# A change to a kernel

A Trainium2 kernel in raw Bass. Each change is traced through the code before it is run; then its result is given, and at the end why.

## The inputs

The reference program's inputs, by name, type and shape:

~~~text
x: float32 [8, 64, 512]
ctx_1024: float32 [8, 256, 256]
L0_xattn_Wq: float32 [512, 2048]
L0_xattn_Wk: float32 [256, 2048]
L0_xattn_Wv: float32 [256, 2048]
L0_xattn_Wo: float32 [2048, 512]
L0_xattn_gq: float32 [128]
L0_xattn_gk: float32 [128]
L0_attn_q_w: float32 [2048, 512]
L0_attn_q_b: float32 [2048]
L0_attn_k_w: float32 [2048, 512]
L0_attn_k_b: float32 [2048]
L0_attn_v_w: float32 [2048, 512]
L0_attn_v_b: float32 [2048]
L0_attn_a_w: float32 [16, 512]
L0_attn_a_b: float32 [16]
L0_attn_b_w: float32 [16, 512]
L0_attn_b_b: float32 [16]
L0_attn_og_w: float32 [2048, 512]
L0_attn_o_w: float32 [512, 2048]
L0_attn_o_b: float32 [512]
L0_ffn_gate_w: float32 [32, 512]
L0_ffn_w1: float32 [32, 512, 352]
L0_ffn_w2: float32 [32, 352, 512]
L0_ffn_w3: float32 [32, 512, 352]
L0_ffn_sw1: float32 [512, 704]
L0_ffn_sw2: float32 [704, 512]
L0_ffn_sw3: float32 [512, 704]
~~~

## The kernel

This version passes the check below. Parts that the changes do not touch are left out, as marked.

~~~python
from contextlib import ExitStack
import concourse.bass as bass
from concourse import mybir
ALU = mybir.AluOpType
ACT = mybir.ActivationFunctionType
AX = mybir.AxisListType
F32 = mybir.dt.float32
F32R = mybir.dt.float32r
I32 = mybir.dt.int32
P = 128
LN_EPS = 1e-5
RMS_EPS = 1e-5
L2_EPS = 1e-12
TOP_K = 6
def perceiver_block(nc, x_in, ctx_in, ctxT_in, Wq, Wk, WkT, Wv, Wo, gq, gk,
# ... lines 16 to 29 left out
    RSD = float(P) ** -0.5
    stack = ExitStack()
    with stack:
        def sem(name):
            return stack.enter_context(nc.semaphore(name))
        def sbuf(where, name, shape, dt=F32):
            return where.enter_context(nc.sbuf_tensor(name, shape, dt))
# ... lines 37 to 132 left out
        E = gwT.shape[1]
# ... lines 134 to 138 left out
        MI = E + T * TOP_K // P
        ML = MI + 5
        moe = ExitStack()
# ... lines 142 to 149 left out
        take = sbuf(moe, "take", [P, 2], I32)
        give = sbuf(moe, "give", [P, 2], I32)
        gw_h = sbuf(moe, "gw_h", [P, DC, E], F32R)
        gw_l = sbuf(moe, "gw_l", [P, DC, E], F32R)
        gateT = sbuf(moe, "gateT", [E, T])
        gate = sbuf(moe, "gate", [P, TT, E])
# ... lines 156 to 158 left out
        top_f = sbuf(moe, "top_f", [P, TT, 8])
        hots = sbuf(moe, "hots", [P, 2, TT * TOP_K * E])
        hot = hots[:, 0, :].rearrange("p (t k n) -> p t k n", t=TT, k=TOP_K)
        hotp = hots[:, 1, :].rearrange("p (t k n) -> p t k n", t=TT, k=TOP_K)
        home = hots[:, :, 0:T]
        iota_t = sbuf(moe, "iota_t", [P, T])
        chosen = sbuf(moe, "chosen", [P, TT, E])
        before = sbuf(moe, "before", [P, TT + 1, E])
        chosen4 = sbuf(moe, "chosen4", [P, E, CT])
        pos = sbuf(moe, "pos", [P, TT, E])
        slot_f = sbuf(moe, "slot_f", [P, TT, TOP_K])
        slot_i = sbuf(moe, "slot_i", [P, 3, TT * TOP_K], I32)
        slot_rm = sbuf(moe, "slot_rm", [P, 2, TT * TOP_K])
        iota_e = sbuf(moe, "iota_e", [P, P])
        strict = sbuf(moe, "strict", [P, P])
        part = sbuf(moe, "part", [P, 3])
        part_i = sbuf(moe, "part_i", [P, 3], I32)
        tok_1 = sbuf(moe, "tok_1", [P, TT])
        spare = sbuf(moe, "spare", [P, 1])
        tl_f = sbuf(moe, "tl_f", [P, 2, ML])
        tl = sbuf(moe, "tl", [P, ML], I32)
        wl = sbuf(moe, "wl", [P, ML])
        valid_B = sbuf(moe, "valid_B", [P, P])
        below = sbuf(moe, "below", [P, E])
# ... lines 183 to 192 stand in the diff
        W2 = FC * D
        SEATS = TT * TOP_K * P
        w2_and_lists = sbuf(moe, "w2_and_lists", [P, 2 * W2 + TT * TOP_K * (P + 2 * ML)])
        w2_raw = w2_and_lists[:, 0:4 * W2].rearrange("p (w c d) -> p w c d", w=4, c=FC)
        seat = w2_and_lists[:, 2 * W2:2 * W2 + SEATS].rearrange("p (q n) -> p q n", n=P)
        item = w2_and_lists[:, 2 * W2 + SEATS:].rearrange("p (q a n) -> p q a n", a=2, n=ML)
        y_back = [xn_c, w2_and_lists[:, 4 * W2:4 * W2 + TT * D].rearrange("p (t d) -> p t d", t=TT)]
        moe.close()
        xn_dram = nc.dram_tensor("xn_scratch", [T + P, D], F32)
        y_dram = [nc.dram_tensor(f"y_scratch{k}", [T + P, D], F32) for k in range(2)]
        rk_dram = nc.dram_tensor("rk_scratch", [H, NKV], F32)
        consts = sem("consts")
        x_in_s, ctx_in_s, g_in_s = sem("x_in"), sem("ctx_in_s"), sem("g_in")
        ctxT_arrived = [sem(f"ctxT_arrived{g}") for g in range(4)]
        wk_arrived = [sem(f"wk_arrived{g}") for g in range(4)]
        dve_step = sem("dve_step")
        xn_ready, xT_ps, xT_hi_s, xT_ready = sem("xn_ready"), sem("xT_ps"), sem("xT_hi_s"), sem("xT_ready")
        cT_hi_s, cT_ready, wk_hi_s, wk_ready = sem("cT_hi_s"), sem("cT_ready"), sem("wk_hi_s"), sem("wk_ready")
        k_ps, sqk_ready, sqk_free = sem("k_ps"), sem("sqk_ready"), sem("sqk_free")
        rkT_ready, scratch_io = sem("rkT_ready"), sem("scratch_io")
        small_ps, small_dve, small_hi, small_lo, small_act = (
            sem("small_ps"), sem("small_dve"), sem("small_hi"), sem("small_lo"), sem("small_act"))
        PS_RKT, PS_BETAT, PS_BETA, PS_LOGITST, PS_LOGITS, PS_POS, PS_PREFIX, PS_LIST, PS_TOKENS = 2, 3, 4, 5, 6, 7, 8, 9, 10
        AC_BETA, AC_LOGITS = 1, 2
# ... lines 217 to 246 left out
        d_read, acc_turn, past_loads = sem("d_read"), sem("acc_turn"), sem("past_loads")
# ... lines 248 to 251 left out
        w2_in = [sem("w2_in0"), sem("w2_in1")]
        w13_hi_s, w13_ready = sem("w13_hi_s"), sem("w13_ready")
# ... lines 254 to 256 left out
        hT_ps, hT_ready, d_ps = sem("hT_ps"), sem("hT_ready"), sem("d_ps")
        steps = [0]
        def mm3(out_ap, lh, ll, rh, rl, first=True, last=True):
            nc.tensor.matmul(out_ap, lh, rh, start=first, stop=False)
# ... lines 261 to 309 left out
        def xo_act_weights(e, i):
            if not isinstance(i, int) or i > 0:
# ... lines 312 to 335 left out
        def xo_dve(e, i):
            for t in range(TT):
                e.wait_ge(y_ps, i * TT + (t + 1))
                e.tensor_tensor(x[:, t, :], x[:, t, :], ps[:, YB[t], :], ALU.add).then_inc(x_ready, 1)
        def spans():
            return ((1, 4, 0), (4, 5, 1), (5, 6, 2), (6, 7, 3), (7, HP, None))
        def wo_load(e, W, loads):
# ... lines 343 to 352 left out
            with e.Fori(len(loads) + 1, HP) as i:
                for k in range(2):
                    e.wait_ge(wo_ready, i * 2 + (H + k - 1))
                    e.dma_start(wo_raw[:, k:k + 1, :], Wr[bass.ds(i * 2 + k, 1)].rearrange("h p n -> p h n"))\
                        .then_inc(wo_in[k], 16)
        def wo_act_head(e, i, k):
# ... lines 359 to 362 left out
            e.activation(ao_h[:, k:k + 1, :], aoT[:, bass.ds(i * 2 + k, 1), :], ACT.Copy).then_inc(wo_hi_s, 1)
        def wo_dve_head(e, i, k):
            e.wait_ge(wo_hi_s, i * 2 + (H + k + 1))
            e.tensor_tensor(ao_l[:, k:k + 1, :], aoT[:, bass.ds(i * 2 + k, 1), :], ao_h[:, k:k + 1, :],
# ... lines 367 to 373 left out
        def wo_act(e):
            for a, b, between in spans():
# ... lines 376 to 378 left out
                if between is not None:
                    ex_act_w13(e, between // 2, between % 2, 1, between // 2 + 2)
        def wo_dve(e):
            for a, b, between in spans():
# ... lines 383 to 385 left out
                if between is not None:
                    ex_dve_w13(e, between // 2, between % 2, between + 1, between // 2 + 2)
# ... lines 388 to 391 left out
        def wo_pe_tile(k, t, first=False, last=False):
            tk = slice(t * P, (t + 1) * P)
            return mm3(ps[:, t, :], ao_h[:, k, tk], ao_l[:, k, tk], wo_h[:, k, :], wo_l[:, k, :], first, last)
# ... lines 395 to 397 left out
        def wo_pe_head(e, i, k, first=False):
            wo_pe_wait(e, i, k)
            for t in range(TT):
                m = wo_pe_tile(k, t, first)
            m.then_inc(wo_mm, 1)
        def wo_pe_first(e):
            wo_pe_head(e, 0, 0, first=True)
            wo_pe_head(e, 0, 1)
        def wo_pe(e):
# ... lines 407 to 414 left out
            e.sem_inc(wo_mm, 1)
# ... lines 416 to 458 left out
        def xa_dve_scores(e, i, j):
            bb = slice(2 * j, 2 * j + 2)
            e.wait_ge(s_ps, i * 4 + (j + 1))
            if isinstance(i, int) and i == 0:
# ... lines 463 to 500 left out
        def xa_pe_q(e, p, k):
            if not isinstance(p, int) or p > 0:
# ... lines 503 to 622 left out
        def la_act(e, i, more):
            for n in range(4):
                e.wait_ge(kq_ps, i * 4 + (n + 1))
                bias = kq_b[:, n // 2, bass.ds(i * 2 + n % 2, 1)]
# ... lines 627 to 645 left out
        def la_dve(e, i):
# ... lines 647 to 662 left out
            for g in range(2):
                e.wait_ge(v_ps, i * 2 + (g + 1))
                e.tensor_tensor(vt[:, 2 * g:2 * g + 2, :], ps[:, 4 + g, :].rearrange("p (t n) -> p t n", t=2),
                                v_bias[:, bass.ds(i * 2 * P, 2 * P)].unsqueeze(1).to_broadcast([P, 2, 2 * P]),
                                ALU.add).then_inc(v_biased, 1)
                if g == 0:
# ... lines 669 to 673 left out
                    e.tensor_tensor(v_scale[:, :, :], k_r[:, :, :],
                                    beta[:, :, bass.ds(i * 2, 2)].rearrange("p t h -> p h t"), ALU.mult).then_inc(k_scaled, 1)
# ... lines 676 to 689 left out
            for k in range(2):
                e.wait_ge(o_ps, i * 2 + (k + 1))
                e.wait_ge(q_gated, i * 2 + (k + 1))
                e.tensor_tensor(aoT[:, bass.ds(i * 2 + k, 1), :], ps[:, 4 + k:5 + k, :], sg[:, k:k + 1, :],
                                ALU.mult).then_inc(ao_ready, 1)
        NSH = 2 * TT
# ... lines 696 to 700 left out
            return slice((FC - 1) * P, FF) if c == FC - 1 else slice(c, (FC - 1) * P, FC - 1)
        def item_value(e, row, m, most=1):
            return e.value_load(lst[0:1, row, bass.ds(m, 1)], min_val=0, max_val=most)
        def slot(w):
            return w if isinstance(w, int) else bass.ds(w, 1)
        def ex_up(lh, ll, k, w, ready):
            for n, s in ((0, h1_ps), (1, h3_ps)):
                nc.tensor.wait_ge(w13_ready, ready + (n - 1))
                for c in range(DC):
                    m = mm3(ps[:, 2 * n + k, 0:FF], lh(c), ll(c), w13_h[:, slot(w), n, c, :], w13_l[:, slot(w), n, c, :],
                            c == 0, c == DC - 1)
                m.then_inc(s, 1)
        def ex_hT(e, k, u):
            e.wait_ge(h_ready, u + 1)
            e.wait_ge(hT_ready, u)
            for c in range(FC):
                m = e.transpose(ps[0:FW[c], 5, c * P:(c + 1) * P], h[:, k, fcs(c)], ident[:, :])
            m.then_inc(hT_ps, 1)
        def ex_down(e, k, u, w, landed, bank_free=None):
            e.wait_ge(hT_ready, u + 1)
            if bank_free is not None:
                e.wait_ge(d_read, bank_free)
            e.wait_ge(landed[0], landed[1])
            for c in range(FC):
# ... lines 725 to 734 stand in the diff
        def ex_dve_w13(e, k, n, count, raw):
            e.wait_ge(w13_hi_s, count)
            e.tensor_tensor(w13_l[:, k, n, :, :], w13_raw[:, slot(raw), n, :, :], w13_h[:, k, n, :, :], ALU.subtract).then_inc(w13_ready, 1)
        def ex_act_silu(e, k, u):
            e.wait_ge(h1_ps, u + 1)
            e.activation(h1[:, k, :], ps[:, k, 0:FF], ACT.Silu).then_inc(h1_ready, 1)
        def ex_dve_h(e, k, u):
            e.wait_ge(h1_ready, u + 1)
            e.wait_ge(h3_ps, u + 1)
            e.tensor_tensor(h[:, k, :], h1[:, k, :], ps[:, 2 + k, 0:FF], ALU.mult).then_inc(h_ready, 1)
        def ex_act_hT(e, k, u):
            e.wait_ge(hT_ps, u + 1)
            whole, r = (FC - 1) * P, slice(0, FW[-1])
            e.activation(hT[:, k, 0:FC - 1, :].rearrange("p c n -> p (c n)"), ps[:, 5, 0:whole], ACT.Copy)
            e.activation(hT[r, k, FC - 1, :], ps[r, 5, whole:whole + P], ACT.Copy).then_inc(hT_ready, 1)
        def ex_act_xT(e, m, k):
            e.wait_ge(xeT_ps, m + 1)
            e.activation(xeT_h[:, k, :, :].rearrange("p c n -> p (c n)"), ps[:, 4, :], ACT.Copy).then_inc(xeT_hi_s, 1)
        def ex_dve_xT(e, m, k):
            e.wait_ge(xeT_hi_s, m + 1)
            e.tensor_tensor(xeT_l[:, k, :, :].rearrange("p c n -> p (c n)"), ps[:, 4, :],
                            xeT_h[:, k, :, :].rearrange("p c n -> p (c n)"), ALU.subtract).then_inc(xeT_ready, 1)
        def ex_pe_xT(e, k, n):
            e.wait_ge(xe_in[k], n * 16)
            for c in range(DC):
                last = e.transpose(ps[:, 4, c * P:(c + 1) * P], xe[:, k, strided(c)], ident[:, :])
            last.then_inc(xeT_ps, 1)
        def ex_pe(e, i, k, first=False, last=False):
            m = i * 2 + k
            e.wait_ge(xeT_ready, m + 1)
            if not last:
# ... lines 766 to 772 stand in the diff
            m = i * 2 + k
            ex_act_hT(e, 1 - k, m + (NSH - 1))
            if last:
# ... lines 776 to 787 stand in the diff
            m = i * 2 + k
            if not isinstance(i, int) or i > 0:
                e.wait_ge(acc_done[k], i * 16)
            if give_away:
                e.tensor_copy(give[:, k:k + 1], tl[:, bass.ds(m, 1)]).then_inc(give_ready, 1)
            e.wait_ge(d_ps, m + (NSH + 1))
            e.tensor_scalar(ob[:, k, :], ps[:, 6 + k, :], wl[:, bass.ds(m, 1)], None, ALU.mult).then_inc(d_read, 1)
        def ex_dve_x(e, u):
            e.wait_ge(d_ps, u + 1)
            if u >= TT:
                e.wait_ge(d_read, u - TT + 1)
            e.tensor_tensor(x[:, u % TT, :], x[:, u % TT, :], ps[:, 6 + u % 2, :], ALU.add).then_inc(d_read, 1)
        def ex_dve(e, i, k, ahead=None, last=False):
            m = i * 2 + k
            if last:
                ex_dve_ob(e, ahead, k)
                ex_dve_h(e, k, m + NSH)
                return
            ex_dve_xT(e, m + 1, 1 - k)
            ex_dve_take(e, m + 3, 1 - k)
            if isinstance(i, int) and i == 0:
                ex_dve_x(e, NSH - 2 + k)
            else:
# ... lines 811 to 817 stand in the diff
            e.tensor_copy(take[:, k:k + 1], tl[:, bass.ds(m, 1)]).then_inc(take_ready, 1)
        def ex_gather(e, k):
            e.indirect_dma_start(xe[:, k, :], None, xn_dram.ap(), bass.IndirectOffsetOnAxis(ap=take[:, k:k + 1], axis=0))\
                .then_inc(xe_in[k], 16)
        def ex_scatter(e, k):
            e.indirect_dma_start(y_dram[k].ap(), bass.IndirectOffsetOnAxis(ap=give[:, k:k + 1], axis=0), ob[:, k, :], None,
                                 compute_op=ALU.add).then_inc(acc_done[k], 16)
        def ex_pool_scatter(e, i, k):
            e.wait_ge(give_ready, i * 2 + (k + 1))
            e.wait_ge(d_read, i * 2 + (k + NSH + 1))
            e.sem_inc(acc_turn, 1)
            ex_scatter(e, k)
        def ex_pool(e, i, k):
            m = i * 2 + k
            e.wait_ge(xeT_ps, m + 2)
            e.wait_ge(take_ready, m + 4)
            e.sem_inc(acc_turn, 1)
            ex_gather(e, 1 - k)
            if not isinstance(i, int) or i > 0:
                ex_pool_scatter(e, i - 1, k)
        def load_w13(e, k, n, raw, ap, **cond):
            e.dma_start(w13_raw[:, slot(raw), n, :, :], ap, **cond).then_inc(w13_in[k][n], 16)
        def load_w2(e, k, w, whole_ap, rest_ap, **cond):
            e.dma_start(w2_raw[:, slot(w), 0:FC - 1, :], whole_ap, **cond).then_inc(w2_in[k], 16)
            e.dma_start(w2_raw[0:FW[-1], slot(w), FC - 1, :], rest_ap, **cond).then_inc(w2_in[k], 16)
        w1_r = w1.rearrange("e (p c) f -> e p c f", p=P)
        w3_r = w3.rearrange("e (p c) f -> e p c f", p=P)
# ... lines 845 to 870 stand in the diff
        def turn_ahead(e):
            return e.value_load(lst[0:1, LOADED, ML:ML + 1], min_val=T * TOP_K // P // 2 - 2, max_val=MI // 2 - 2)
        rsm_ready, rq_ready, rms_ready, mx_ready = sem("rsm_ready"), sem("rq_ready"), sem("rms_ready"), sem("mx_ready")
        ln_var_ready, ln_std_ready, rk_sqrt = sem("ln_var_ready"), sem("ln_std_ready"), sem("rk_sqrt")
        lw_r = [w.rearrange("(c p) (h n) -> h p c n", p=P, n=2 * P) for w in (kwT, qwT, vwT, ogwT)]
        block = stack.enter_context(nc.Block())
        @block.sync
        def _(e):
            def load_ctxT(g):
                kv = slice(g * G4, (g + 1) * G4)
                e.dma_start(ctxT[:, :, kv], ctxT_in.rearrange("(c p) n -> p c n", p=P)[:, :, kv]).then_inc(ctxT_arrived[g], 16)
            def load_wk(g):
                kv = slice(g * G4, (g + 1) * G4)
                e.dma_start(wk_raw[:, :, kv], Wk.rearrange("(c p) n -> p c n", p=P)[:, :, kv]).then_inc(wk_arrived[g], 16)
            load_wk(0)
            load_ctxT(0)
            load_ctxT(1)
            e.dma_start(x[:, :, :], x_in.rearrange("(t p) d -> p t d", p=P)).then_inc(x_in_s, 16)
            load_ctxT(2)
            load_ctxT(3)
            e.dma_start(gqk[:, 0:1], gq.rearrange("(p a) -> p a", a=1)).then_inc(g_in_s, 16)
            e.dma_start(gqk[:, 1:2], gk.rearrange("(p a) -> p a", a=1)).then_inc(g_in_s, 16)
            for g in range(1, 4):
                load_wk(g)
            wq_r = Wq.rearrange("(c p) (h n) -> h p c n", p=P, n=2 * P)
# ... lines 896 to 901 left out
            def pair_weights(p):
                e.wait_ge(wq_ready, p)
                e.dma_start(wq_raw[:, :, :], wq_r[bass.ds(p, 1)].rearrange("h p c n -> p (h c) n")).then_inc(wq_in, 16)
                e.wait_ge(wkT_ready, p)
                e.dma_start(wkT_raw[:, :, :], wkT_r[bass.ds(p, 1)].rearrange("h p k c -> p (h k) c")).then_inc(wkT_in, 16)
# ... lines 907 to 915 left out
            def pair_rest(p):
                e.wait_ge(wv_ready, p)
                e.dma_start(wv_raw[:, :, :], wv_r[bass.ds(p, 1)].rearrange("h p c n -> p (h c) n")).then_inc(wv_in, 16)
                for j in range(JB):
                    e.wait_ge(s_ready, p * 4 + (j - 3))
                    for k in range(2):
                        src = rk_r[bass.ds(p, 1), k, j, :]
# ... lines 923 to 927 left out
            def pair_out(p):
                for k in range(2):
                    e.wait_ge(wo_ready, p * 2 + (k - 1))
                    e.dma_start(wo_raw[:, k:k + 1, :], wo_r[bass.ds(p, 1), k].rearrange("h p n -> p h n")).then_inc(wo_in[k], 16)
# ... lines 932 to 954 left out
            with e.Fori(1, HP) as p:
                for n in range(4):
                    e.wait_ge(lw_ready[n], p)
                    e.dma_start(lw_raw[n][:, :, :], lw_r[n][bass.ds(p, 1)].rearrange("h p c n -> p (h c) n"))\
                        .then_inc(lw_in[n], 16)
            def shared_load(k):
                load_w13(e, k, 0, k + 2, w1_r[E + k])
                load_w13(e, k, 1, k + 2, w3_r[E + k])
            def shared_rest():
                for k in range(2):
                    load_w2(e, k, k, w2_r[E + k], w2_t[E + k])
# ... lines 966 to 970 left out
            last_i = last_turn(e)
# ... lines 972 to 981 left out
            with e.Fori(1, last_i - 1) as i:
# ... lines 983 to 985 left out
            for k in range(2):
                for s, n, uses in ((w13_in[k][0], 16, 3 - k), (w13_in[k][1], 16, 3 - k), (w2_in[k], 32, 2)):
                    e.wait_ge(s, last_i * n + uses * n)
                    e.sem_inc(past_loads, 1)
            e.wait_ge(past_loads, 6)
            e.wait_ge(acc_done[0], last_i * 16)
            e.dma_start(y_back[0][:, :, :], y_dram[0].ap()[0:T, :].rearrange("(t p) d -> p t d", p=P)).then_inc(y0_in, 16)
            e.wait_ge(acc_done[1], last_i * 16)
# ... lines 994 to 999 left out
        def _(e):
# ... lines 1001 to 1035 left out
            e.iota(iota_e[:, :], [[1, P]], base=0, channel_multiplier=0, allow_small_or_imprecise_dtypes=True).then_inc(pool_consts, 1)
# ... lines 1037 to 1041 left out
            e.affine_select(out=below[:, :], in_=below[:, :], compare_op=ALU.is_gt, fill=0.0, base=0,
                            pattern=[[CT, E]], channel_multiplier=-1).then_inc(pool_consts, 1)
# ... lines 1044 to 1048 left out
            last_i = last_turn(e)
# ... lines 1050 to 1058 left out
            with e.Fori(2, last_i) as i:
# ... lines 1060 to 1065 left out
        def _(e):
# ... lines 1067 to 1097 left out
            e.wait_ge(small_dve, DV_SSK)
# ... lines 1099 to 1146 left out
            e.wait_ge(small_dve, DV_KQB)
            with e.Fori(0, HP - 1) as i:
                la_act(e, i, True)
            wo_first(e, wo_act_head)
            la_act(e, HP - 1, False)
            wo_act(e)
            e.wait_ge(x_ready, X2)
            e.wait_ge(moe_in, 16)
            e.activation(gw_h[:, :, :], gw_raw[:, :, :], ACT.Copy).then_inc(small_hi, 1)
            layernorm_act_std(e, 2)
            layernorm_act_hi(e, 2)
            e.wait_ge(small_ps, PS_LOGITST)
            e.activation(gateT[:, :], ps[0:E, 4, :], ACT.Copy).then_inc(small_act, 1)
            for u in range(NSH):
                if u >= 1:
                    ex_act_hT(e, (u - 1) % 2, u - 1)
                ex_act_silu(e, u % 2, u)
                if u == 0:
                    e.wait_ge(rt_dve, 1)
                    for t in range(TT):
                        last = e.activation(gate[:, t, :], ps[:, 4, t * E:(t + 1) * E], ACT.Exp, bias=r_small[:, 0, t:t + 1],
                                            accum_out=r_small[:, 1, t:t + 1])
                    last.then_inc(rt_act, 1)
                if u == NSH - 2:
                    last_act = last_turn(e)
                    ex_act_w13(e, 0, 0, 2, 0)
                    ex_act_w13(e, 0, 1, 2, 0)
            e.wait_ge(h3_ps, NSH)
            ex_act_w13(e, 1, 0, 2, 1)
            ex_act_w13(e, 1, 1, 2, 1)
            ex_act_xT(e, 0, 0)
            ex_act(e, 0, 0)
            ex_act(e, 0, 1)
            with e.Fori(1, last_act) as i:
                ex_act(e, i, 0)
                ex_act(e, i, 1)
            ex_act(e, last_act, 0)
            ex_act(e, last_act, 1, last=True)
            ex_act_hT(e, 1, last_act * 2 + (NSH + 1))
        @block.vector
        def _(e):
            def ctxT_lo(g):
                kv = slice(g * G4, (g + 1) * G4)
                e.wait_ge(cT_hi_s, g + 1)
                e.tensor_tensor(cT_l[:, :, kv], ctxT[:, :, kv], cT_h[:, :, kv], ALU.subtract).then_inc(cT_ready, 1)
            def sums(g, t):
                e.wait_ge(sqk_ready, g * KT + (t + 1))
                e.tensor_reduce(ssk[:, t, bass.ds(g * 4, 4)], sqk[:, t % 2, :].rearrange("p (h n) -> p h n", n=P),
                                AX.X, ALU.add).then_inc(sqk_free, 1)
            e.sem_inc(sqk_free, 4)
            wk_lo(e, 0)
            ctxT_lo(0)
            ctxT_lo(1)
            for t in range(KT):
                sums(0, t)
                if t in (1, 4):
                    ctxT_lo(2 + t // 4)
                if t == KT // 2 - 1:
# ... lines 1205 to 1209 left out
            e.tensor_tensor(gqk[:, 2:3], gqk[:, 0:1], gqk[:, 1:2], ALU.mult).then_inc(small_dve, 1)
# ... lines 1211 to 1218 left out
            e.sem_inc(small_dve, 1)
# ... lines 1220 to 1223 left out
            e.tensor_scalar(ssk[:, :, :], ssk[:, :, :], RSD, None, ALU.mult).then_inc(small_dve, 1)
# ... lines 1225 to 1255 left out
            e.sem_inc(ao_ready, H)
            xo_dve(e, HP - 1)
            def add_y():
                for t in range(TT):
                    e.wait_ge(y_ps, X1 + t + 1)
                    e.tensor_tensor(x[:, t, :], x[:, t, :], ps[:, t, :], ALU.add).then_inc(x_ready, 1)
                e.wait_ge(x_ready, X2)
            def step(ins):
                steps[0] += 1
                ins.then_inc(dve_step, 1)
                e.wait_ge(dve_step, steps[0])
# ... lines 1267 to 1270 left out
            e.tensor_scalar(kq_b[:, :, :], kq_b[:, :, :], RSD, None, ALU.mult).then_inc(small_dve, 1)
            e.wait_ge(small_ps, PS_BETA)
            step(e.tensor_tensor(sp[:, 0, :].rearrange("p (t h) -> p t h", h=H), ps[:, 5, 0:TT * H].rearrange("p (t h) -> p t h", h=H),
                                 bb_B[:, :].unsqueeze(1).to_broadcast([P, TT, H]), ALU.add))
            e.scalar_tensor_tensor(sp[:, 1, :], sp[:, 0, :], -1.0, sp[:, 0, :], ALU.mult, ALU.min).then_inc(sp_dve, 1)
            e.wait_ge(sp_act, 1)
            e.tensor_scalar(sp[:, 2, :], sp[:, 1, :], 1.0, None, ALU.add).then_inc(sp_dve, 1)
            e.wait_ge(sp_dve, 2)
            step(e.tensor_scalar(sp[:, 4, :], sp[:, 2, :], 1.0, None, ALU.subtract))
            step(e.scalar_tensor_tensor(sp[:, 5, :], sp[:, 4, :], 0.0, sp[:, 1, :], ALU.is_equal, ALU.mult))
# ... lines 1281 to 1285 left out
            step(e.tensor_tensor(sp[:, 4, :], sp[:, 4, :], sp[:, 5, :], ALU.add))
            step(e.scalar_tensor_tensor(beta[:, :, :].rearrange("p t h -> p (t h)"), sp[:, 0, :], 0.0, sp[:, 4, :], ALU.max, ALU.add))
            e.wait_ge(lin_late, 32)
            for t in range(TT):
                e.tensor_tensor(x[:, t, :], x[:, t, :], ob_B[:, :], ALU.add).then_inc(dve_step, 1)
# ... lines 1291 to 1302 left out
            def router():
                lg = ps[:, 4, 0:TT * E].rearrange("p (t n) -> p t n", n=E)
# ... lines 1305 to 1308 left out
                step(e.tensor_tensor(gate[:, :, :], gate[:, :, :], r_small[:, 2, :].unsqueeze(2).to_broadcast([P, TT, E]), ALU.mult))
# ... lines 1310 to 1317 left out
            def choices():
                step(e.tensor_copy(top_f[:, :, :], top_i[:, :, :]))
                e.wait_ge(pool_consts, 8)
                for t in range(TT):
                    e.tensor_tensor(hot[:, t, :, :], iota_e[:, 0:E].unsqueeze(1).to_broadcast([P, TOP_K, E]),
                                    top_f[:, t, 0:TOP_K].unsqueeze(2).to_broadcast([P, TOP_K, E]), ALU.is_equal).then_inc(dve_step, 1)
                steps[0] += TT
                e.wait_ge(dve_step, steps[0])
                for t in range(TT):
                    e.tensor_reduce(chosen[:, t, :], hot[:, t, :, :].rearrange("p k n -> p n k"), AX.X, ALU.add).then_inc(dve_step, 1)
# ... lines 1328 to 1330 left out
                for t in range(TT):
                    step(e.tensor_tensor(before[:, t + 1, :], before[:, t, :], chosen[:, t, :], ALU.add))
                e.tensor_copy(chosen4[:, :, :], before[:, TT, :].unsqueeze(2).to_broadcast([P, E, CT])).then_inc(rt_dve, 1)
            def counts():
                e.wait_ge(small_ps, PS_POS)
                step(e.tensor_copy(pos[:, :, :], ps[:, 4, P:P + TT * E].rearrange("p (t n) -> p t n", n=E)))
                step(e.tensor_copy(cnt[:, 0:1], ps[:, 4, 2 * P:2 * P + 1]))
                step(e.tensor_scalar(part_i[:, 1:2], part_i[:, 0:1], 2, None, ALU.arith_shift_right))
                step(e.tensor_scalar(part_i[:, 2:3], part_i[:, 0:1], CT - 1, 7, ALU.bitwise_and, ALU.arith_shift_left))
                step(e.tensor_copy(part[:, 0:2], part_i[:, 1:3]))
                step(e.tensor_scalar(part[:, 2:3], part[:, 1:2], 0.0, None, ALU.is_equal))
                step(e.tensor_tensor(cnt[:, 1:2], cnt[:, 0:1], part[:, 1:2], ALU.is_gt))
                e.tensor_scalar(valid_B[:, :], ones[:, :], cnt[:, 1:2], None, ALU.mult).then_inc(small_dve, 1)
            def places():
                e.wait_ge(small_ps, PS_PREFIX)
                step(e.tensor_copy(cnt[:, 2:4], ps[:, 4, 2 * P + 1:2 * P + 3]))
                step(e.tensor_copy(start[:, :], ps[:, 4, 2 * P + 3:2 * P + 3 + E]))
                e.tensor_scalar(m_hot[:, :], iota_e[:, 0:ML], cnt[:, 2:3], cnt[:, 1:2], ALU.is_equal, ALU.mult).then_inc(small_dve, 1)
                step(e.scalar_tensor_tensor(pos[:, :, :], start[:, :].unsqueeze(1).to_broadcast([P, TT, E]), float(P),
                                            pos[:, :, :], ALU.mult, ALU.add))
                for t in range(TT):
                    e.tensor_tensor(hotp[:, t, :, :], hot[:, t, :, :], pos[:, t, :].unsqueeze(1).to_broadcast([P, TOP_K, E]),
                                    ALU.mult).then_inc(dve_step, 1)
                steps[0] += TT
                e.wait_ge(dve_step, steps[0])
                step(e.tensor_reduce(slot_f[:, :, :].rearrange("p t k -> p (t k)"), hotp[:, :, :, :].rearrange("p t k n -> p (t k) n"),
                                     AX.X, ALU.add))
                step(e.tensor_copy(slot_i[:, 0, :], slot_f[:, :, :].rearrange("p t k -> p (t k)")))
                step(e.tensor_scalar(slot_i[:, 1, :], slot_i[:, 0, :], P - 1, None, ALU.bitwise_and))
                step(e.tensor_scalar(slot_i[:, 2, :], slot_i[:, 0, :], 7, None, ALU.arith_shift_right))
                step(e.tensor_copy(slot_rm[:, :, :], slot_i[:, 1:3, :]))
            def lists():
                e.wait_ge(small_ps, PS_LIST)
                step(e.memset(lst_f[:, :, :], 0.0))
                step(e.tensor_copy(lst_f[0:1, EXPERT, 0:ML], ps[0:1, 4, LC:LC + ML]))
                step(e.tensor_scalar(lst_j[0:1, 0:ML], ps[0:1, 4, LC + ML:LC + 2 * ML], 1.0 / P, None, ALU.mult))
                step(e.tensor_scalar(lst_f[0:1, EXPERT, ML:ML + 1], cnt[0:1, 3:4], 1.0, None, ALU.subtract))
# ... lines 1368 to 1385 stand in the diff
                    e.tensor_tensor(seat[:, q, :], iota_e[:, :].unsqueeze(1).to_broadcast([P, TOP_K, P]),
                                    slot_rm[:, 0, q].unsqueeze(2).to_broadcast([P, TOP_K, P]), ALU.is_equal).then_inc(dve_step, 1)
                steps[0] += TT
            def items():
                for t in range(TT):
                    q = slice(t * TOP_K, (t + 1) * TOP_K)
                    e.tensor_tensor(item[:, q, 0, :], iota_e[:, 0:ML].unsqueeze(1).to_broadcast([P, TOP_K, ML]),
                                    slot_rm[:, 1, q].unsqueeze(2).to_broadcast([P, TOP_K, ML]), ALU.is_equal).then_inc(dve_step, 1)
                steps[0] += TT
                e.wait_ge(dve_step, steps[0])
                for t in range(TT):
                    q = slice(t * TOP_K, (t + 1) * TOP_K)
                    e.tensor_tensor(item[:, q, 1, :], item[:, q, 0, :],
                                    top_w[:, t, 0:TOP_K].unsqueeze(2).to_broadcast([P, TOP_K, ML]), ALU.mult).then_inc(dve_step, 1)
                steps[0] += TT
                e.wait_ge(dve_step, steps[0])
                for t in range(TT):
                    q = slice(t * TOP_K, (t + 1) * TOP_K)
                    e.tensor_scalar(item[:, q, 0, :], item[:, q, 0, :], tok_1[:, t:t + 1], None, ALU.mult).then_inc(dve_step, 1)
                steps[0] += TT
                e.wait_ge(dve_step, steps[0])
                e.sem_inc(small_dve, 1)
            def tokens():
                e.wait_ge(small_ps, PS_TOKENS)
                rows = ps[:, 4, LC:LC + 2 * ML]
                step(e.tensor_scalar(tl_f[:, 0, :], rows[:, 0:ML], 0.0, spare[:, 0:1], ALU.is_equal, ALU.mult))
                step(e.scalar_tensor_tensor(tl_f[:, 1, :], rows[:, 0:ML], 1.0, tl_f[:, 0, :], ALU.subtract, ALU.add))
                step(e.tensor_copy(wl[:, :], rows[:, ML:2 * ML]))
                e.tensor_copy(tl[:, :], tl_f[:, 1, :]).then_inc(small_dve, 1)
            router_steps = (router, choices, counts, places, lambda: (lists(), seats()), items, tokens)
            for u in range(NSH):
                if u >= 2:
                    ex_dve_x(e, u - 2)
                ex_dve_h(e, u % 2, u)
                if u == NSH - 2:
                    for n in range(2):
                        ex_dve_w13(e, 0, n, 5 + n, 0)
                if u < len(router_steps):
                    router_steps[u]()
                if u == NSH - 2:
                    e.wait_ge(small_dve, DV_TOKENS)
                    ex_dve_take(e, 0, 0)
                    ex_dve_take(e, 1, 1)
            last_i = last_turn(e)
            ex_dve_w13(e, 1, 0, 7, 1)
            ex_dve_xT(e, 0, 0)
            ex_dve_take(e, 2, 0)
            ex_dve_w13(e, 1, 1, 8, 1)
            for m in range(4):
                ex_dve(e, m // 2, m % 2)
            with e.Fori(2, last_i) as i:
                ex_dve(e, i, 0)
                ex_dve(e, i, 1)
            ahead_i = turn_ahead(e)
            ex_dve(e, last_i, 0, ahead_i)
            e.wait_ge(pool_consts, 9)
            for k in range(2):
                e.tensor_scalar(home[:, k, :], iota_t[:, :], tl_f[:, 1, bass.ds(last_i * 2 + k, 1)], None,
                                ALU.is_equal).then_inc(home_ready, 1)
            ex_dve(e, last_i, 1, ahead_i, last=True)
            for k in range(2):
                ex_dve_ob(e, last_i, k, give_away=False)
            e.wait_ge(y0_in, 16)
            for t in range(TT):
                e.tensor_tensor(x[:, t, :], x[:, t, :], y_back[0][:, t, :], ALU.add).then_inc(y_sum, 1)
            for t in range(TT):
                e.wait_ge(y1_in, 16)
                e.wait_ge(y_sum, t + 1)
                e.tensor_tensor(x[:, t, :], x[:, t, :], y_back[1][:, t, :], ALU.add).then_inc(y_sum, 1)
            for t in range(TT):
                e.wait_ge(last_ps, t + 1)
                e.wait_ge(y_sum, TT + t + 1)
                e.tensor_tensor(x[:, t, :], x[:, t, :], ps[:, t, :], ALU.add).then_inc(out_ready, 1)
        @block.tensor
        def _(e):
            e.wait_ge(consts, 5)
            def keys(g, t, first=False):
                if t % 4 == 0 and first:
# ... lines 1464 to 1468 left out
                for c in range(CC):
                    m = mm3(ps[:, 4 + t % 4, :], cT_h[:, c, tk], cT_l[:, c, tk],
                            wk_h[:, c, bass.ds(g * G4, G4)], wk_l[:, c, bass.ds(g * G4, G4)], c == 0, c == CC - 1)
# ... lines 1472 to 1482 left out
            e.wait_ge(small_dve, DV_RK)
# ... lines 1484 to 1518 left out
            e.sem_inc(wo_mm, H)
# ... lines 1520 to 1536 left out
            for c in range(DC):
                m = mm3(ps[0:E, 4, :], gw_h[:, c, :], gw_l[:, c, :], xT_hi[:, c, :], xT_lo[:, c, :], c == 0, c == DC - 1)
            m.then_inc(small_ps, 1)
            def logits():
                e.wait_ge(small_act, AC_LOGITS)
                for t in range(TT):
                    m = e.transpose(ps[:, 4, t * E:(t + 1) * E], gateT[:, t * P:(t + 1) * P], ident[0:E, 0:E])
                m.then_inc(small_ps, 1)
            def running():
                e.wait_ge(rt_dve, 2)
                e.wait_ge(pool_consts, 8)
                at = slice(P, P + TT * E)
# ... lines 1549 to 1553 left out
            def prefix():
                e.wait_ge(small_dve, DV_VALID)
# ... lines 1556 to 1558 left out
                e.matmul(ps[:, 4, c + 2:c + 2 + E], valid_B[:, :], below[:, :], start=True, stop=True).then_inc(small_ps, 1)
            def order():
                e.wait_ge(small_dve, DV_ORDER)
                for n, at in enumerate((LC, LC + ML, 2 * P)):
                    m = e.matmul(ps[0:1, 4, at:at + ML], part[:, n:n + 1], m_hot[:, :], start=True, stop=True)
                m.then_inc(small_ps, 1)
            def tokens():
                e.wait_ge(small_dve, DV_SEATS)
                for q in range(TT * TOP_K):
                    m = e.matmul(ps[:, 4, LC:LC + 2 * ML], seat[:, q, :], item[:, q, :, :].rearrange("p a n -> p (a n)"),
# ... lines 1569 to 1571 left out
            for u in range(NSH):
                t, w = u % TT, u // TT
                tk = slice(t * P, (t + 1) * P)
                if u >= 2:
                    e.wait_ge(h_ready, u - 1)
                ex_up(lambda c: xT_hi[:, c, tk], lambda c: xT_lo[:, c, tk], u % 2, w, 2 * w + 2)
                if u in router_steps:
                    router_steps[u]()
                if u >= 1:
                    ex_down(e, (u - 1) % 2, u - 1, (u - 1) // TT, (w2_in[(u - 1) // TT], 32),
                            u - 2 if u > 2 else None)
                if u == NSH - 1:
                    last_i = last_turn(e)
                    e.wait_ge(small_dve, DV_TOKENS)
                    ex_pe_xT(e, 0, 1)
                ex_hT(e, u % 2, u)
            ex_pe(e, 0, 0, True)
            ex_pe(e, 0, 1)
            with e.Fori(1, last_i) as i:
                ex_pe(e, i, 0)
                ex_pe(e, i, 1)
            ex_pe(e, last_i, 0)
            ex_pe(e, last_i, 1, last=True)
            def to_tokens(k, t):
                return e.matmul(ps[:, t, :], home[:, k, t * P:(t + 1) * P], ob[:, k, :], start=k == 0, stop=k == 1)
# ... lines 1597 to 1603 stand in the diff
            e.wait_ge(d_read, last_i * 2 + (NSH + 2))
            for t in range(TT):
                to_tokens(1, t).then_inc(last_ps, 1)
def kernel(x, ctx_1024, L0_xattn_Wq, L0_xattn_Wk, L0_xattn_Wv, L0_xattn_Wo, L0_xattn_gq, L0_xattn_gk,
           L0_attn_q_w, L0_attn_q_b, L0_attn_k_w, L0_attn_k_b, L0_attn_v_w, L0_attn_v_b, L0_attn_a_w, L0_attn_a_b,
           L0_attn_b_w, L0_attn_b_b, L0_attn_og_w, L0_attn_o_w, L0_attn_o_b, L0_ffn_gate_w, L0_ffn_w1, L0_ffn_w2,
           L0_ffn_w3, L0_ffn_sw1, L0_ffn_sw2, L0_ffn_sw3):
    import numpy as np
    import concourse.bacc as bacc
    from concourse import mybir
    from concourse.bass_utils import run_bass_kernel_spmd
    x, ctx = np.asarray(x), np.asarray(ctx_1024)
    tokens, ctx = x.reshape(-1, x.shape[-1]), ctx.reshape(-1, ctx.shape[-1])
    w1, w2, w3 = (np.asarray(w) for w in (L0_ffn_w1, L0_ffn_w2, L0_ffn_w3))
    dim, inter = w1.shape[1:]
    halves = np.asarray(L0_ffn_sw1).shape[1] // inter
    def halved(w):
        return np.asarray(w).reshape(dim, halves, inter).transpose(1, 0, 2)
    host = {
        "x_in": tokens, "ctx_in": ctx, "ctxT_in": ctx.T,
        "Wq": L0_xattn_Wq, "Wk": L0_xattn_Wk, "WkT": np.asarray(L0_xattn_Wk).T, "Wv": L0_xattn_Wv, "Wo": L0_xattn_Wo,
        "gq": L0_xattn_gq, "gk": L0_xattn_gk,
        "qwT": np.asarray(L0_attn_q_w).T, "q_b": L0_attn_q_b, "kwT": np.asarray(L0_attn_k_w).T, "k_b": L0_attn_k_b,
        "vwT": np.asarray(L0_attn_v_w).T, "v_b": L0_attn_v_b, "bwT": np.asarray(L0_attn_b_w).T, "b_b": L0_attn_b_b,
        "ogwT": np.asarray(L0_attn_og_w).T, "owT": np.asarray(L0_attn_o_w).T, "o_b": L0_attn_o_b,
# ... lines 1629 to 1643 left out
~~~

## The check

Each version is built for the chip and then run in the instruction-level simulator with its race detector on. The run must end, and the outputs must be finite and agree with the reference within bounds. A version can fail by a data race, a semaphore race, a deadlock, NaN or inf, wrong values, a read of memory that it has not written, or a refusal by the build. The simulator fills memory that was never written with NaN and refuses most reads of bytes that still belong to an earlier tile.

## Change 1, to the kernel above

~~~diff
--- before.py
+++ after.py
@@ -183,10 +183,10 @@
         start = sbuf(moe, "start", [P, E])
         cnt = sbuf(moe, "cnt", [P, 4])
         m_hot = sbuf(moe, "m_hot", [P, ML])
-        EXPERT, LOADED, SLOT, ODD, HIGH, W2SLOT, W2LATE = range(7)
-        lst_f = sbuf(moe, "lst_f", [1, 7, ML + 1])
+        EXPERT, LOADED, SLOT, ODD, FIRST, HELD = range(6)
+        lst_f = sbuf(moe, "lst_f", [1, 6, ML + 1])
         lst_j = sbuf(moe, "lst_j", [1, ML + 1])
-        lst = sbuf(moe, "lst", [1, 7, ML + 1], I32)
+        lst = sbuf(moe, "lst", [1, 6, ML + 1], I32)
         w13_raw = sbuf(moe, "w13_raw", [P, 4, 2, DC, FF])
         w13_h = sbuf(moe, "w13_h", [P, 2, 2, DC, FF], F32R)
         w13_l = sbuf(moe, "w13_l", [P, 2, 2, DC, FF], F32R)
@@ -725,10 +725,8 @@
                 r = slice(0, FW[c])
                 m = e.matmul(ps[:, 6 + k, :], hT[r, k, c, :], w2_raw[r, slot(w), c, :], start=c == 0, stop=c == FC - 1)
             m.then_inc(d_ps, 1)
-        def raw_slot(e, m, k):
-            if isinstance(m, int):
-                return m % 4
-            return item_value(e, HIGH, m) * 2 + k
+        def raw_slot(e, m):
+            return item_value(e, FIRST, m, 3)
         def ex_act_w13(e, k, n, use, raw):
             e.wait_ge(w13_in[k][n], use * 16)
             e.activation(w13_h[:, k, n, :, :], w13_raw[:, slot(raw), n, :, :], ACT.Copy).then_inc(w13_hi_s, 1)
@@ -766,7 +764,7 @@
                 ex_pe_xT(e, 1 - k, i + (k + 1))
             e.wait_ge(h_ready, m + (NSH - 1))
             ex_up(lambda c: xeT_h[:, k, c, :], lambda c: xeT_l[:, k, c, :], k, item_value(e, SLOT, m), m * 2 + 6)
-            ex_down(e, 1 - k, m + (NSH - 1), 1 if first else item_value(e, W2SLOT, m - 1, 3),
+            ex_down(e, 1 - k, m + (NSH - 1), 1 if first else item_value(e, FIRST, m - 1, 3),
                     (w2_in[1], 32) if first else (w2_in[1 - k], i * 32 + (k + 1) * 32), m + (NSH - 2))
             ex_hT(e, k, m + NSH)
         def ex_act(e, i, k, last=False):
@@ -776,12 +774,12 @@
                 ex_act_silu(e, k, m + NSH)
                 return
             odd = item_value(e, ODD, m + 1)
+            raw = None if isinstance(m, int) and m == 0 else raw_slot(e, m + 1)
             ex_act_xT(e, m + 1, 1 - k)
             ex_act_silu(e, k, m + NSH)
             if isinstance(m, int) and m == 0:
                 return
             e.wait_ge(h3_ps, m + odd + NSH)
-            raw = raw_slot(e, m + 1, 1 - k)
             ex_act_w13(e, 1 - k, 0, i + (k + 2), raw)
             ex_act_w13(e, 1 - k, 1, i + (k + 2), raw)
         def ex_dve_ob(e, i, k, give_away=True):
@@ -811,7 +809,7 @@
                 ex_dve_ob(e, i - 1 if ahead is None else ahead, k)
             ex_dve_h(e, k, m + NSH)
             if not isinstance(m, int) or m > 0:
-                raw = raw_slot(e, m + 1, 1 - k)
+                raw = raw_slot(e, m + 1)
                 ex_dve_w13(e, 1 - k, 0, m * 2 + 7, raw)
                 ex_dve_w13(e, 1 - k, 1, m * 2 + 8, raw)
         def ex_dve_take(e, m, k):
@@ -845,26 +843,30 @@
         w2_r = w2[:, 0:(FC - 1) * P, :].rearrange("e (p c) d -> e p c d", p=P)
         w2_t = w2[:, (FC - 1) * P:FF, :]
         def ex_load_w13(e, m, k, before):
-            ex, new, raw = item_value(e, EXPERT, m, E - 1), item_value(e, LOADED, m), raw_slot(e, m, k)
+            ex, new = item_value(e, EXPERT, m, E - 1), item_value(e, LOADED, m)
+            static = isinstance(m, int) and m < 4
+            raw, held = (m, 0) if static else (raw_slot(e, m), item_value(e, HELD, m, 3))
             for n, w in enumerate((w1_r, w3_r)):
-                if not isinstance(m, int) or m >= 2:
+                if not static:
+                    e.wait_ge(w13_ready, m * 2 + (held * 2 + (n - 3)))
+                    e.sem_inc(acc_turn, 1)
+                elif m >= 2:
                     e.wait_ge(w13_ready, m * 2 + (n - 3))
                 e.wait_ge(w13_in[k][n], before * 16)
-                cond = {} if isinstance(m, int) and m < 2 else {"cond": new}
-                load_w13(e, k, n, raw, w[bass.ds(ex, 1)].rearrange("e p c f -> p (e c) f"), **cond)
+                load_w13(e, k, n, raw, w[bass.ds(ex, 1)].rearrange("e p c f -> p (e c) f"), cond=new)
         def ex_load_w2(e, m, k, before):
             ex, new = item_value(e, EXPERT, m, E - 1), item_value(e, LOADED, m)
-            w = m % 4 if isinstance(m, int) else raw_slot(e, m, k)
+            w = m if isinstance(m, int) and m < 4 else raw_slot(e, m)
             if isinstance(m, int) and m < 2:
                 e.wait_ge(d_ps, TT * (m + 1))
             elif isinstance(m, int) and m < 4:
                 e.wait_ge(small_ps, PS_TOKENS)
             else:
-                e.wait_ge(d_ps, m + item_value(e, W2LATE, m, 3) + (NSH - 3))
+                e.wait_ge(d_ps, m + item_value(e, HELD, m, 3) + (NSH - 3))
                 e.sem_inc(acc_turn, 1)
             e.wait_ge(w2_in[k], before * 32)
             load_w2(e, k, w, w2_r[bass.ds(ex, 1)].rearrange("e p c d -> p (e c) d"),
-                    w2_t[bass.ds(ex, 1)].rearrange("e p d -> p (e d)"), **({} if isinstance(m, int) and m < 4 else {"cond": new}))
+                    w2_t[bass.ds(ex, 1)].rearrange("e p d -> p (e d)"), cond=new)
         def last_turn(e):
             e.wait_ge(small_dve, DV_LISTS)
             return e.value_load(lst[0:1, EXPERT, ML:ML + 1], min_val=T * TOP_K // P // 2 - 1, max_val=MI // 2 - 1)
@@ -1368,18 +1370,16 @@
                 step(e.tensor_copy(lst_f[0:1, LOADED, 0:ML], ps[0:1, 4, 2 * P:2 * P + ML]))
                 step(e.tensor_tensor(lst_f[0:1, SLOT, 0:ML], iota_e[0:1, 0:ML], lst_j[0:1, 0:ML], ALU.subtract))
                 step(e.tensor_copy(lst_f[0:1, ODD, 1:ML + 1], lst_j[0:1, 0:ML]))
-                step(e.tensor_copy(lst_f[0:1, HIGH, 0:ML], iota_e[0:1, 0:ML]))
-                step(e.tensor_copy(lst_f[0:1, W2SLOT, 0:ML], lst_f[0:1, SLOT, 0:ML]))
-                step(e.tensor_scalar(lst_f[0:1, W2LATE, 3:ML + 1], lst_j[0:1, 0:ML - 2], 1.0, None, ALU.is_equal))
+                step(e.tensor_copy(lst_f[0:1, FIRST, 0:ML], lst_f[0:1, SLOT, 0:ML]))
+                step(e.tensor_scalar(lst_f[0:1, HELD, 3:ML + 1], lst_j[0:1, 0:ML - 2], 1.0, None, ALU.is_equal))
                 for j in (2, 3):
-                    step(e.scalar_tensor_tensor(lst_f[0:1, W2LATE, 3:ML + 1], lst_j[0:1, j - 1:ML + j - 3], float(j),
-                                                lst_f[0:1, W2LATE, 3:ML + 1], ALU.is_equal, ALU.add))
+                    step(e.scalar_tensor_tensor(lst_f[0:1, HELD, 3:ML + 1], lst_j[0:1, j - 1:ML + j - 3], float(j),
+                                                lst_f[0:1, HELD, 3:ML + 1], ALU.is_equal, ALU.add))
                 step(e.tensor_copy(lst[0:1, :, :], lst_f[0:1, :, :]))
-                step(e.tensor_scalar(lst[0:1, HIGH, 0:ML], lst[0:1, HIGH, 0:ML], 1, None, ALU.arith_shift_right))
-                step(e.tensor_scalar(lst[0:1, W2SLOT, 0:ML], lst[0:1, W2SLOT, 0:ML], 3, None, ALU.bitwise_and))
+                step(e.tensor_scalar(lst[0:1, FIRST, 0:ML], lst[0:1, FIRST, 0:ML], 3, None, ALU.bitwise_and))
                 step(e.tensor_scalar(lst[0:1, EXPERT, ML:ML + 1], lst[0:1, EXPERT, ML:ML + 1], 1, None, ALU.arith_shift_right))
                 step(e.tensor_scalar(lst[0:1, LOADED, ML:ML + 1], lst[0:1, EXPERT, ML:ML + 1], 1, None, ALU.subtract))
-                e.tensor_scalar(lst[0:1, SLOT:HIGH + 1, :], lst[0:1, SLOT:HIGH + 1, :], 1, None, ALU.bitwise_and).then_inc(small_dve, 1)
+                e.tensor_scalar(lst[0:1, SLOT:ODD + 1, :], lst[0:1, SLOT:ODD + 1, :], 1, None, ALU.bitwise_and).then_inc(small_dve, 1)
             def seats():
                 for t in range(TT):
                     q = slice(t * TOP_K, (t + 1) * TOP_K)
@@ -1597,7 +1597,7 @@
             e.wait_ge(home_ready, 2)
             e.wait_ge(d_read, last_i * 2 + (NSH + 1))
             to_tokens(0, 0)
-            ex_down(e, 1, last_i * 2 + (NSH + 1), item_value(e, W2SLOT, last_i * 2 + 1, 3), (w2_in[1], last_i * 32 + 64),
+            ex_down(e, 1, last_i * 2 + (NSH + 1), item_value(e, FIRST, last_i * 2 + 1, 3), (w2_in[1], last_i * 32 + 64),
                     last_i * 2 + NSH)
             for t in range(1, TT):
                 to_tokens(0, t)
~~~

### Trace

1. Hunks in order.
- Row names: HIGH, W2SLOT, W2LATE become FIRST (4) and HELD (5); `lst_f` and `lst` shrink from 7 rows to 6.
- `raw_slot` now reads FIRST instead of computing `HIGH * 2 + k`.
- `ex_pe`: the w2 slot comes from FIRST.
- `ex_act`: `raw` is loaded earlier. `ex_dve`: new `raw_slot` signature.
- `ex_load_w13`: slot FIRST, a wait lengthened by HELD, an `acc_turn` increment, and `cond=new` always.
- `ex_load_w2`: slot FIRST, HELD, `cond=new` always.
- `lists()`: row construction and the final mask range.
- The last `ex_down` reads FIRST.

2. What the rows mean. `part` holds the expert (`>> 2`), the block offset (`CT - 1`, `<< 7`) and "block is 0". `order()` sums them by item position, so `lst_j[m]` is the block number j (scaled by `1.0 / P`) and LOADED is 1 only for j=0. SLOT starts as m − j, the expert's first item. FIRST copies it before the last mask and is ANDed with 3, giving 0..3, inside `item_value(..., 3)`. For j=0,1,2 at m=8,9,10, FIRST is 0,0,0.

3. Are all rows finished before their readers? `memset` covers all six rows. Each operation before the final AND is inside `step`, which waits for completion. The final AND over `lst[0:1, SLOT:ODD + 1, :]` covers rows 2 and 3, which are exactly SLOT and ODD; FIRST was masked earlier. It carries the `small_dve` increment, and `last_turn` waits DV_LISTS. The printed engine programs call `last_turn` before the item loops. Closed by that wait.

4. HELD. `lst_f[.., 3:ML+1]` has ML−2 elements, as do `lst_j[0:ML-2]`, `[1:ML-1]` and `[2:ML]`. HELD[m] = (j[m−3]==1) + (j[m−2]==2) + (j[m−1]==3). `float(j)` is only the comparison value, so each term adds 1. This counts the repeats belonging to item m−4. With m−4 first of three blocks, HELD is 2.

5. Does the longer w13 wait protect the raw slot? The shared experts give `w13_ready` 4 increments; item r gives 2r+5 and 2r+6, which agrees with `m * 2 + 6` in `ex_up`. Loading m into slot m%4 waits for `m*2 + held*2 + n - 3`, which is 2(m−4+held)+5+n, the conversion of the last item using the old weights. For m=8, held 0, n=0 it is 13 = item 4; with held 2 it is 17 = item 6. DVE increments after ACT's read through `w13_hi_s`, so both readers are covered. If m−4 was not a first item, the slot's older owner is at most m−8, with last use m−5. This closes for loaded items.

6. From m=4 on, a repeated item aims at the live slot FIRST. Is that a write against a reader? Its LOADED is 0 and the DMA is conditional, so no bytes move. The old code already needed a skipped load to count on its semaphore, since `ex_act_w13` waits `use * 16` for every item. Whether the detector counts a skipped target is not shown; with no bytes written there is no conflicting access in the printed code.

7. Are converted weights still right? In `ex_act` at step m, item m+1 is written to `w13_h[1-k]` after `h3_ps >= m + odd + NSH`. ODD[m+1] is j[m]&1. If j[m]=1, item m itself reads slot (m−1)&1 = 1−k, and the extra 1 waits for it. If j[m]=2, item m reads slot k, so the previous use suffices. For j=2 the conversion rewrites the expert's own h slot, now from its own raw slot, so PE gets the right weights. m=10 of the run 8,9,10 reads raw 0 into h 0, and SLOT is 0.

8. w2. The wait `d_ps >= m + HELD + NSH - 3` names the down product of item m−4+HELD, counting NSH shared products first. The down product reads FIRST(m−1), the same value as W2SLOT. Slots 0 and 1 held the shared w2; slots 2 and 3 may be skipped for repeats, but no item then reads them, since FIRST names only loaded slots. The first `ex_down` uses literal slot 1 with `(w2_in[1], 32)`; the load for item 1 waits `d_ps >= TT * 2`, which is all NSH shared products. Closed.

9. w13 for m<2 was unconditional and is now conditional. Item 0 always has j=0. Item 1 has j=1 if the first expert in the list holds more than 128 tokens. Then slot 1 is not loaded, since shared loads go to `k + 2` = slots 2 and 3. ACT still runs `ex_act_w13(e, 1, 0, 2, 1)` and DVE `ex_dve_w13(e, 1, 0, 7, 1)` on raw slot 1. That would read bytes not written under this name. PE would ignore the product, because SLOT[1] = 0, and a j=2 item would reconvert from raw 0. So the hazard is a read of unwritten memory, data dependent. `chosen4` as [P, E, CT] against 128 partitions suggests E=32 and CT=4, hence about 512·6/32 = 96 tokens per expert; more than 128 in the first one is possible, not implied. Whether the bytes carry earlier data from an overlaid phase depends on left-out allocation lines.

10. Static and dynamic edges. For static items 2 and 3 the wait is unchanged: m=2 needs 1 and 2, m=3 needs 3 and 4, the shared conversions out of slots 2 and 3. From m=4 the dynamic path is used even with integer m. The final counts `(3 - k)` show one extra even w13 load, m = 2·last_i+2. Its wait reaches at most conversion 2·last_i+1, which does happen; its row index is at most MI, below ML.

11. Can the longer wait deadlock? At worst held=3 makes load m wait for conversion m−1, done at step m−2. That step needs the load of m−1 and down products up to m−4. A cycle would need Sync to place w2 of an item that old behind this load; the order is in left-out lines. The printed final counts put w13 only one item past w2 at the end, which makes a cycle unlikely but does not show the order of the first loads.

12. Neighbours. `raw` is read earlier in `ex_act` from a list that no longer changes. For m=0 it is None and the function returns before use. `acc_turn` gains increments, and no printed line waits on it. Operand types and engines are unchanged, and the list tensors shrink.

13. Weighing. The slot algebra, the hold counts and the h-buffer waits agree. The riskiest new access is the raw slot 1 conversion when item 1 is a repeat; it closes only if the first expert fits one block, which LOADED[1]=1 then makes a real load. The forecast is a pass, with a read of unwritten memory as the leading alternative.

Verdict before the run: it passes the check (chance of passing: 73 in 100).

### Result

The version read memory that it had not written, or went out of bounds.

~~~text
RuntimeError: Attempt to read data for sbuf tensor w13_raw (id: 142) accessed memory that's potentially conflicting with
  - xn_b (line 36, 
~~~

## Trying a fix

Step 9: item 1 is likely a repeat, so `cond=new` skips slot 1 of `w13_raw`, whose bytes still belong to `xn_b`, and fixed conversions read it. Slot 1 needs its load. The same slip leaves `w2_raw` slots 2 and 3 unfilled for padding items. The message is cut.

~~~diff
--- before.py
+++ after.py
@@ -854,5 +854,6 @@
                     e.wait_ge(w13_ready, m * 2 + (n - 3))
                 e.wait_ge(w13_in[k][n], before * 16)
-                load_w13(e, k, n, raw, w[bass.ds(ex, 1)].rearrange("e p c f -> p (e c) f"), cond=new)
+                cond = {} if isinstance(m, int) and m < 2 else {"cond": new}
+                load_w13(e, k, n, raw, w[bass.ds(ex, 1)].rearrange("e p c f -> p (e c) f"), **cond)
         def ex_load_w2(e, m, k, before):
             ex, new = item_value(e, EXPERT, m, E - 1), item_value(e, LOADED, m)
@@ -867,5 +868,5 @@
             e.wait_ge(w2_in[k], before * 32)
             load_w2(e, k, w, w2_r[bass.ds(ex, 1)].rearrange("e p c d -> p (e c) d"),
-                    w2_t[bass.ds(ex, 1)].rearrange("e p d -> p (e d)"), cond=new)
+                    w2_t[bass.ds(ex, 1)].rearrange("e p d -> p (e d)"), **({} if isinstance(m, int) and 2 <= m < 4 else {"cond": new}))
         def last_turn(e):
             e.wait_ge(small_dve, DV_LISTS)
~~~

Slots 0 and 1 of `w13_raw` are now always written before the fixed conversions, and slots 2 and 3 already hold the shared experts. A repeated item 1 loads its own expert's weights, so its conversion stays right. Slots 2 and 3 of `w2_raw` are filled after `PS_TOKENS`. Semaphore counts and waits do not move. The remaining risk is a race in the new slot reuse through `FIRST` and `HELD` that the first failure hid; the wait arithmetic speaks against it. Chance of passing: 85 in 100.

The patched version passed the check.

The message names `w13_raw`, and only the first hunk touches the loads of that tensor, so the pass bears out, on the simulator only (no chip run), that the loads of items 0 and 1 were the fault. Neither the message nor the run names the slot or shows that item 1 was a repeat. That it was slot 1 follows from the code: item 0 is a first block and is loaded either way. The patch cures it by filling slot 1, and gives up conditional `w13_raw` loads for items 0 and 1 and `w2_raw` loads for items 2 and 3. The `w2_raw` hunk was not tested alone. "unfilled for padding items" is too broad: a later item with LOADED 1 may fill those slots, and without any load they still hold what `seats()` wrote through `seat`, which lies over the same bytes of `w2_and_lists`.

## Why change 1 failed

Before change 1 the line `cond = {} if isinstance(m, int) and m < 2 else {"cond": new}` protected the literal slot 1: its load went out even for a repeat. The shared experts load only slots 2 and 3 (`load_w13(e, k, 0, k + 2, ...)`).

The deciding rule, refusal of bytes of an earlier tile, is the check's. On a chip (not run) the stale weights would go to `w13_h` half 1, while a repeat takes SLOT[1] = 0, and any later item using half 1 reconverts it first. By the code, the result would not use them.

The trace in hindsight. Step 9 found the exact fault, then set it aside as "possible, not implied" on an average of 96 tokens per expert, worked out from sizes that it inferred. An average does not bound the first expert, and the code provides for repeats through LOADED; that was enough to rank the read first. Step 13 made the pass depend on the first expert fitting one block, which no printed line ensures.

Step 6 tested repeated items only as writers, not the literal readers. Step 8's remark that FIRST names only loaded slots fails for a padding item: its `m_hot` column is zero, so its block number and LOADED are 0 and FIRST is its own number ANDed with 3, loaded or not. The second hunk of the patched version guards slots 2 and 3 of `w2_raw` against that, without a run that shows the need.

To carry over. When a load becomes conditional, list every reader of its destination, including prologue calls with a literal slot, and check that, when the condition is false, each one reads bytes that something else has written and that do not still belong to an earlier tile, and that the result is right with those values.
